# A change to a kernel

A Trainium2 kernel in raw Bass for eight cores. Each change is traced through the code before it is run; then its result is given, and at the end why.

## The inputs

From the reference program:

~~~python
kernel_name = 'mk_adaln_d1_jaxref_1024_6d6243'
~~~

The reference program's inputs, by name, type and shape, before any split over the cores:

~~~text
L0_attn_x: float32 [8, 4096, 1024]
L0_attn_k1: float32 [16, 1024]
L0_attn_k2: float32 [16, 1024]
L0_attn_k3: float32 [16, 1024]
L0_attn_a1: float32 [16, 64, 1]
L0_attn_a2: float32 [16, 64, 1]
L0_attn_b1: float32 [16, 64, 1]
L0_attn_b2: float32 [16, 64, 1]
L0_attn_c: float32 [16, 64, 1]
L0_attn_value_weight: float32 [16, 1024, 64]
L0_attn_output_weight: float32 [16, 1024, 64]
L0_ffn_routing_token: float32 [1024]
L0_ffn_light_gamma: float32 [1024]
L0_ffn_light_w1: float32 [1024, 512]
L0_ffn_light_b1: float32 [512]
L0_ffn_light_w2: float32 [512, 1024]
L0_ffn_light_b2: float32 [1024]
L0_ffn_heavy_gamma: float32 [1024]
L0_ffn_heavy_w1: float32 [1024, 4096]
L0_ffn_heavy_b1: float32 [4096]
L0_ffn_heavy_w2: float32 [4096, 1024]
L0_ffn_heavy_b2: float32 [1024]
L0_c: float32 [8, 1024]
L0_wmod: float32 [1024, 6144]
~~~

## The kernel

This version passes the check below. Parts that the changes do not touch are left out, as marked.

~~~python
import numpy as np
from contextlib import ExitStack
import concourse.bass as bass
import concourse.mybir as mybir
from concourse.bass_utils import run_bass_kernel_spmd
F32 = mybir.dt.float32
BF16 = mybir.dt.bfloat16
I32 = mybir.dt.int32
AF = mybir.ActivationFunctionType
ALU = mybir.AluOpType
AX = mybir.AxisListType
IOA = bass.IndirectOffsetOnAxis
B, N, D = 8, 4096, 1024
H = 16
NCH = 32
STR = 1028
NSUP = 1024
NG = NSUP // 128
NITER = 49
NBIS = 46
DH, DL = 4096, 512
BIGF = float(1 << 20)
PIH = 1.5707963267948966
NEARLY = 17
FIX_CHUNKS, FIX_PER = 7, 7
BIS_CHUNKS, BIS_PER = 16, 3
NXS = 8
MASK_CHUNK = FIX_CHUNKS + BIS_CHUNKS
class Count:
    def __init__(self):
        self.n = 0
    def up(self):
        self.n += 1
        return 1
SEMS = (
    "consts_sp", "consts_pool", "cvec", "wm0", "wm1", "wv", "k123", "ow", "rtok",
    "mod_out", "mod_in", "iota", "gb_row", "lb2", "hb2", "lb1", "lg", "hg", "lw1", "lw2",
    "onesq", "onesqb", "hw1", "hw2_0", "hw2_1", "hw2_2", "hw2_3", "scat0", "scat1", "scat2", "goff", "hb1",
    "xg0", "xg1", "y_add", "spill", "y0", "y1",
    "silu", "modmm", "modev", "modrow_a", "modrow_b", "mabs", "modfT", "modf", "modfb", "bc_mm", "bc_ev",
    "sbr_red", "sbr_mm", "sbr_ev", "bias_mm", "bias_ev", "folded", "trig_b", "sinu", "g12", "cosv", "pmm", "pev",
    "arena", "kcol",
    "negm", "stat1", "hbf", "hbf_used", "hTe", "xproj", "vals", "proj_read", "cr", "dx", "pe2x", "p2c", "p2e",
    "cv", "vals_read", "cum", "tot", "carry", "t1", "den_read", "rden", "num", "outbf", "outbf_used", "oTe", "oproj",
    "xm", "negm2", "stat2", "h2b", "stat3", "sred", "st2", "z2w",
    "dve", "act",
    "gb_mm", "gb_ev", "lb2g", "hb2g", "lwf", "es_in", "es", "rt_v", "rt_t", "rt_own", "dve2",
    "l_hbf", "l_tp", "l_hT", "l_w1", "l_gel", "l_tp2", "l_oT", "l_w2", "l_xo", "hw1f", "hw2f", "slots",
    "h_hbf", "h_tp", "h_hT", "h_w1", "h_gel", "h_tp2", "h_oT", "h_w2", "h_ev",
)
def build():
    nc = bass.Bass("TRN2", target_bir_lowering=False)
    T = {}
    S = {}
    with ExitStack() as ctx:
        _declare(nc, ctx, T)
        for name in SEMS:
            S[name] = ctx.enter_context(nc.semaphore(name))
        for k in range(NXS):
            S["x", k] = ctx.enter_context(nc.semaphore(f"x{k}"))
        with nc.Block() as block:
            @block.sync
            def _(e):
                sp_program(e, T, S)
            @block.scalar
            def _(e):
                act_program(e, T, S)
            @block.vector
            def _(e):
                dve_program(e, T, S, nc)
            @block.tensor
            def _(e):
                pe_program(e, T, S)
            @block.gpsimd
            def _(e):
                pool_program(e, T, S)
    return nc
def _declare(nc, ctx, T):
    def d(name, shape, dtype=F32, kind="ExternalInput"):
        T[name] = nc.dram_tensor(name, list(shape), dtype, kind=kind).ap()
    def sb(name, shape, dtype=F32):
        T[name] = ctx.enter_context(nc.sbuf_tensor(name, list(shape), dtype))[:]
    def ps(name, shape, dtype=F32):
        T[name] = ctx.enter_context(nc.psum_tensor(name, list(shape), dtype))[:]
    d("x_in", [N, D]); d("cvecF", [128, 8]); d("wmod", [D, 6 * D])
    d("WV", [D, D]); d("OW", [D, D]); d("K123", [D, 48])
    d("trigF", [128, 40])
    d("rtok", [1, D]); d("lgF", [128, 8]); d("hgF", [128, 8])
    d("lw1", [D, DL]); d("lw2", [DL, D]); d("hw1", [D, DH]); d("hw2", [DH, D])
    d("lb1", [1, DL]); d("lb2", [1, D]); d("hb1", [1, DH]); d("hb2", [1, D])
    d("c_U", [128, 128]); d("c_id", [128, 128])
    d("c_ones1", [1, 128]); d("c_ones2", [128, 128])
    d("c_rs", [4, 3 * 128]); d("c_oh3", [128, 9])
    d("c_rrow", [128, 128]); d("c_ncrow", [128, NCH]); d("c_iotaw", [128, NCH * 8], I32)
    d("y", [N, D], kind="ExternalOutput")
    d("d_mod", [1, 6 * D], kind="Internal")
    d("d_x", [N, STR], kind="Internal")
    d("d_goff", [NSUP, 8], I32, kind="Internal")
    ps("pVA", [128, 512]); ps("pVB", [128, 512]); ps("pX", [128, 512])
    ps("pCA", [128, 512]); ps("pCB", [128, 512]); ps("pCR", [128, 512])
    ps("pT", [128, 1024], BF16); ps("pTOT", [128, 512])
    sb("x", [128, NCH * STR])
    sb("WVb", [128, 8 * 1024], BF16)
    sb("OWb", [128, 8 * 1024], BF16)
    sb("K123b", [128, 8 * 48], BF16)
    sb("Ub", [128, 128], BF16)
    sb("idb", [128, 128], BF16)
    sb("ones1b", [1, 128], BF16); sb("ones1f", [1, 128], F32)
    sb("rsb", [4, 3 * 128], BF16); sb("oh3b", [128, 9], BF16)
    sb("biasrow", [1, 1072], BF16)
    sb("CB1b", [128, 1024]); sb("SBb", [128, 1024]); sb("Rb", [128, 1024])
    sb("carry_acc", [4, 512])
    sb("cvt", [128, 1024], BF16)
    sb("sbr_col", [128, 1])
    sb("p1s", [128, 512]); sb("p2s", [128, 512])
    sb("s_sb", [128, NCH]); sb("es", [128, NCH])
    sb("hbf", [128, 1024], BF16); sb("hT", [128, 1024], BF16)
    sb("crbf", [128, 16], BF16)
    sb("carry", [4, 512], BF16)
    sb("big1", [128, 2048])
    sb("outbf", [128, 1024], BF16); sb("outT", [128, 1024], BF16)
    sb("cp1", [128, 16]); sb("cpc", [128, 16]); sb("dxc", [128, 32]); sb("dx", [128, 32])
    sb("p2c", [128, 16]); sb("p2e", [128, 16]); sb("pe2x", [128, 16])
    sb("den", [128, 16]); sb("rden", [128, 16]); sb("dent", [128, 16])
    sb("bst", [128, 8]); sb("bcnt", [128, 1], BF16)
    sb("h2", [128, 1024])
    sb("tA", [128, 1]); sb("tB", [128, 1]); sb("tC", [128, 1]); sb("tD", [128, 1])
    sb("tE", [128, 1]); sb("tG", [128, 1]); sb("tH", [128, 1])
    sb("r0", [1, 8]); sb("kcol", [128, 6])
    x = T["x"]
    base = NEARLY * STR
    def xv(off, nfloat):
        assert off + nfloat <= (NCH - NEARLY) * STR, (off, nfloat)
        return x[:, base + off: base + off + nfloat]
    T["v_g1"] = xv(0, 1024)
    T["v_g2"] = xv(1024, 1024)
    T["v_sv"] = xv(2048, 256)
    T["v_cvv"] = xv(2304, 256)
    T["v_su"] = xv(2560, 128)
    T["v_cu"] = xv(2688, 128)
    T["v_rr"] = xv(2816, 128)
    T["v_ncr"] = xv(2944, 32)
    T["v_wpc"] = (xv(3072, 1024).bitcast(BF16), xv(4096, 1024).bitcast(BF16))
    T["v_GAb"] = xv(5120, 1024)
    T["v_row1"] = xv(6144, 1024)[0:1, :]
    T["v_row2"] = xv(7168, 1024)[0:1, :]
    T["v_stg"] = xv(8192, 128)[0:48, :]
    T["modrow"] = xv(8704, 6144)[0:1, :]
    T["modF"] = xv(14848, 48)
    T["modFb"] = xv(14896, 24).bitcast(BF16)
    T["trigp"] = xv(14920, 40)
    T["tF3"] = T["p2s"][:, 96:128]
    T["slot_i32"] = T["p2s"][:, 384:416].bitcast(I32)
    T["eqb"] = T["p2s"][:, 416:432].bitcast(BF16)
    T["supb"] = T["p2s"][:, 432:448].bitcast(BF16)
    T["rowP"] = T["p2s"][:, 448:480][0:1, :]
    T["rowQ"] = T["p2s"][:, 480:512][0:1, :]
    T["hb2gb"] = T["carry_acc"][:, 0:512].bitcast(BF16)[0:1, :]
    T["tF"] = T["p1s"][:, 416:448]
    T["tF2"] = T["p1s"][:, 448:480]
    T["t1v"] = T["big1"][:, 0:1024]
    T["t2v"] = T["big1"][:, 1024:2048]
    T["z2"] = T["big1"][:, 1024:2048]
    T["z2a"] = T["big1"][:, 0:1024]
    T["hb1bA"] = T["Rb"][:, 0:1024].bitcast(BF16)[0:1, :]
    T["hb1bB"] = T["big1"][:, 0:1024].bitcast(BF16)[0:1, :]
    T["iotaw"] = T["p1s"][:, 0:256].bitcast(I32)
    T["msk"] = T["p1s"][:, 256:288]
    T["gehi"] = T["p1s"][:, 288:320]
    T["eqm"] = T["p1s"][:, 320:352]
    T["msup"] = T["p1s"][:, 384:416]
    T["goff"] = T["p2s"][:, 0:NG * 8].bitcast(I32)
    T["lb1b"] = T["p2s"][:, 128:384].bitcast(BF16)[0:1, :]
    T["cvA"] = T["cvt"][:, 0:512]
    T["cvB"] = T["cvt"][:, 512:1024]
    T["GBb2"] = T["Rb"]
    T["lb2gb"] = T["biasrow"][0:1, 0:1024]
    T["v_lw1b"] = T["WVb"][:, 0:4096]
    T["v_lw2b"] = T["WVb"][:, 4096:8192]
    T["v_hw1b"] = x[:, 0:16384].bitcast(BF16)
    T["v_hw2b"] = x[:, 16448:32832].bitcast(BF16)
# ... lines 182 to 190 left out
    T["h_tps"] = (T["pT"], T["pTOTb"])
def xrow(T, c):
    return T["x"][:, c * STR: c * STR + 1024]
def pad(T, c, k):
    return T["x"][:, c * STR + 1024 + k: c * STR + 1024 + k + 1]
def heads(ap, n):
    return ap.rearrange("p (h a) -> p h a", h=n)
def per_head(ap, n):
    return ap.unsqueeze(2).to_broadcast([128, n, 64])
def sp_program(e, T, S):
# ... lines 201 to 205 left out
    for c in range(NEARLY):
        if c >= NXS:
            e.wait_ge(S["x", c % NXS], 16 * (c // NXS))
        e.dma_start(xrow(T, c), T["x_in"][c * 128:(c + 1) * 128, :]).then_inc(S["x", c % NXS], 16)
    e.wait_ge(S["modrow_a"], 2)
    e.wait_ge(S["modrow_b"], 2)
# ... lines 212 to 216 left out
    for c in range(NEARLY, NCH):
        if c >= NXS:
            e.wait_ge(S["x", c % NXS], 16 * (c // NXS))
        e.dma_start(xrow(T, c), T["x_in"][c * 128:(c + 1) * 128, :]).then_inc(S["x", c % NXS], 16)
    for c in range(NCH):
        e.wait_ge(S["st2"], c + 1)
        e.dma_start(T["d_x"][c * 128:(c + 1) * 128, :],
                    T["x"][:, c * STR:(c + 1) * STR]).then_inc(S["spill"], 16)
    e.wait_ge(S["sred"], NCH)
    e.dma_start(T["Rb"][0:1, 0:1024], T["d_mod"][0:1, 5120:6144]).then_inc(S["gb_row"], 16)
    e.dma_start(T["h2"][0:1, 0:1024], T["lb2"]).then_inc(S["lb2"], 16)
    e.dma_start(T["dx"][:, 0:8], T["lgF"]).then_inc(S["lg"], 16)
    e.dma_start(T["dx"][:, 8:16], T["hgF"]).then_inc(S["hg"], 16)
    e.dma_start(T["iotaw"], T["c_iotaw"]).then_inc(S["iota"], 16)
    e.wait_ge(S["oproj"], NCH)
# ... lines 232 to 246 left out
def pool_program(e, T, S):
# ... lines 248 to 267 left out
    for c in range(NCH):
        e.wait_ge(S["t1"], c + 1)
        e.tensor_tensor(T["t1v"], T["t1v"], T["t2v"], ALU.add).then_inc(S["num"], 1)
        e.wait_ge(S["num"], c + 1)
        e.wait_ge(S["rden"], c + 1)
        if c > 0:
            e.wait_ge(S["outbf_used"], c)
        e.tensor_tensor(heads(T["outbf"], 16), heads(T["t1v"], 16), per_head(T["rden"], 16),
                        ALU.mult).then_inc(S["outbf"], 1)
    e.wait_ge(S["sred"], NCH)
    e.dma_start(T["lb1b"], T["lb1"]).then_inc(S["lb1"], 16)
    e.wait_ge(S["vals"], NCH)
    e.dma_start(T["v_lw1b"].rearrange("p (s o) -> p s o", s=8),
                T["lw1"].rearrange("(s p) o -> p s o", p=128)).then_inc(S["lw1"], 16)
# ... lines 282 to 308 left out
    def gather(g):
        if g >= 2:
            e.wait_ge(S["h_hbf"], g - 1)
        e.indirect_dma_start(T["xg"][g % 2], None, T["d_x"],
                             IOA(T["goff"][:, g * 8: g * 8 + 1], 0)).then_inc(S[f"xg{g % 2}"], 16)
    for g in range(NG):
        gather(g)
        if g > 0:
# ... lines 317 to 319 left out
            e.indirect_dma_start(T["y"], IOA(T["goff"][:, (g - 1) * 8: (g - 1) * 8 + 1], 0),
                                 T["h_f"][(g - 1) % 2], None, compute_op=ALU.add).then_inc(S["y_add"], 16)
    e.wait_ge(S["h_ev"], NG)
    e.wait_ge(S["y_add"], 16 * (NG - 1))
    e.indirect_dma_start(T["y"], IOA(T["goff"][:, (NG - 1) * 8: (NG - 1) * 8 + 1], 0),
                         T["h_f"][(NG - 1) % 2], None, compute_op=ALU.add).then_inc(S["y_add"], 16)
def act_program(e, T, S):
    act = Count()
    mr = T["modrow"]
    row1, row2 = T["v_row1"], T["v_row2"]
    e.wait_ge(S["cvec"], 16)
    e.activation(T["hbf"][:, 0:8], T["h2"][:, 0:8], AF.Silu).then_inc(S["silu"], 1)
    for q in range(3):
        e.wait_ge(S["modmm"], 8 * (q + 1))
        for g, bank in enumerate(("pVA", "pVB", "pX", "pCA")):
            e.copy(mr[:, q * 2048 + g * 512: q * 2048 + (g + 1) * 512],
                   T[bank][0:1, :]).then_inc(S["modev"], 1)
    e.wait_ge(S["modev"], 8)
    e.sign(row1, mr[:, 2048:3072]).then_inc(S["mabs"], 1)
    e.activation(row2, mr[:, 2048:3072], AF.Abs).then_inc(S["mabs"], 1)
    e.wait_ge(S["modev"], 12)
    e.wait_ge(S["modrow_a"], 2)
    e.sign(row1, mr[:, 5120:6144]).then_inc(S["mabs"], 1)
    e.activation(row2, mr[:, 5120:6144], AF.Abs).then_inc(S["mabs"], 1)
    e.wait_ge(S["mod_in"], 16)
    e.activation(T["hT"][0:48, 0:128], T["v_stg"], AF.Copy).then_inc(S["modfT"], 1)
    e.wait_ge(S["modfT"], 2)
    e.copy(T["modF"], T["pT"][:, 0:48]).then_inc(S["modf"], 1)
    e.wait_ge(S["modf"], 1)
    e.copy(T["modFb"], T["modF"]).then_inc(S["modfb"], 1)
    for k, dst in enumerate(("CB1b", "SBb", "Rb", "v_GAb")):
        for hcol in range(2):
            e.wait_ge(S["bc_mm"], 2 * k + hcol + 1)
            e.copy(T[dst][:, hcol * 512:(hcol + 1) * 512], T["pVB"]).then_inc(S["bc_ev"], 1)
    e.wait_ge(S["sbr_mm"], 1)
    e.copy(T["sbr_col"], T["pVB"][:, 0:1]).then_inc(S["sbr_ev"], 1)
    for grp, (lo, hi) in enumerate(((0, 512), (512, 1024), (1024, 1072))):
        e.wait_ge(S["bias_mm"], grp + 1)
        e.copy(T["biasrow"][:, lo:hi], T["pCB"][0:1, 0:hi - lo]).then_inc(S["bias_ev"], 1)
    tg = T["trigp"]
    e.wait_ge(S["consts_sp"], 64)
    e.wait_ge(S["trig_b"], 1)
    e.wait_ge(S["kcol"], 1)
    n = 0
    for ser in range(2):
        acol = tg[:, 16 * ser: 16 * ser + 8]
        bcol = tg[:, 16 * ser + 8: 16 * ser + 16]
        bpi = T["dx"] if ser == 0 else T["dxc"]
        pdst = T["p1s"] if ser == 0 else T["p2s"]
        for k in range(8):
            if n > 0:
                e.wait_ge(S["g12"], n)
            e.activation(T["v_su"], T["v_rr"], AF.Sin, scale=acol[:, k:k + 1]).then_inc(S["sinu"], 1)
            e.activation(T["v_cu"], T["v_rr"], AF.Sin, bias=T["kcol"][:, 0:1],
                         scale=acol[:, k:k + 1]).then_inc(S["sinu"], 1)
            e.activation(T["v_sv"][:, k * 32:(k + 1) * 32], T["v_ncr"], AF.Sin,
                         bias=bcol[:, k:k + 1], scale=acol[:, k:k + 1])
            e.activation(T["v_cvv"][:, k * 32:(k + 1) * 32], T["v_ncr"], AF.Sin,
                         bias=bpi[:, k:k + 1], scale=acol[:, k:k + 1]).then_inc(S["cosv"], 1)
            n += 1
            for hh in range(2):
                h = 2 * k + hh
                e.wait_ge(S["pmm"], 16 * ser + h + 1)
                e.copy(pdst[:, h * 32:(h + 1) * 32], T["pX"][:, 0:32]).then_inc(S["pev"], 1)
    def second_norm(c):
        e.wait_ge(S["negm2"], c + 1)
        if c > 0:
            e.wait_ge(S["sred"], c)
        e.activation(T["z2a"], xrow(T, c), AF.Square, bias=T["tE"][:, 0:1],
                     accum_out=T["tG"][:, 0:1]).then_inc(S["act"], act.up())
        e.wait_ge(S["act"], act.n)
        e.activation(T["tG"], T["tG"], AF.Ln, scale=T["kcol"][:, 1:2],
                     bias=T["kcol"][:, 2:3]).then_inc(S["act"], act.up())
        e.wait_ge(S["act"], act.n)
        e.activation(T["tG"], T["tG"], AF.Exp, scale=T["kcol"][:, 3:4]).then_inc(S["stat2"], 1)
        e.wait_ge(S["h2b"], c + 1)
        e.activation(T["z2a"], T["h2"], AF.Square, accum_out=T["tH"][:, 0:1]).then_inc(S["act"], act.up())
        e.wait_ge(S["act"], act.n)
        e.activation(T["tH"], T["tH"], AF.Ln, bias=T["kcol"][:, 4:5]).then_inc(S["act"], act.up())
        e.wait_ge(S["act"], act.n)
        e.activation(T["tH"], T["tH"], AF.Exp, scale=T["kcol"][:, 3:4],
                     bias=T["kcol"][:, 5:6]).then_inc(S["stat3"], 1)
    def copy_out(c):
        e.wait_ge(S["outbf_used"], c + 1)
        if c > 0:
            e.wait_ge(S["oproj"], c)
        e.copy(T["outT"], T["pT"]).then_inc(S["oTe"], 1)
    for c in range(NCH):
        e.wait_ge(S["negm"], c + 1)
        if c > 0:
            e.wait_ge(S["hbf_used"], c)
        e.activation(T["hbf"], xrow(T, c), AF.Square, bias=T["tB"][:, 0:1],
                     accum_out=T["tC"][:, 0:1]).then_inc(S["act"], act.up())
        e.wait_ge(S["act"], act.n)
        e.activation(T["tC"], T["tC"], AF.Ln, scale=T["kcol"][:, 1:2],
                     bias=T["kcol"][:, 2:3]).then_inc(S["act"], act.up())
        e.wait_ge(S["act"], act.n)
        e.activation(T["tC"], T["tC"], AF.Exp, scale=T["kcol"][:, 3:4]).then_inc(S["stat1"], 1)
        e.wait_ge(S["hbf_used"], c + 1)
        if c > 0:
            e.wait_ge(S["vals"], c)
        e.copy(T["hT"], T["pT"]).then_inc(S["hTe"], 1)
        if c > 0:
            copy_out(c - 1)
        e.wait_ge(S["proj_read"], c + 1)
        if c > 0:
            e.wait_ge(S["tot"], c)
            e.wait_ge(S["rden"], c)
        e.activation(T["crbf"], T["cpc"], AF.Exp).then_inc(S["cr"], 1)
        e.activation(T["dx"], T["dxc"], AF.Exp).then_inc(S["dx"], 1)
        e.wait_ge(S["p2c"], c + 1)
        e.activation(T["p2e"], T["p2c"], AF.Exp).then_inc(S["p2e"], 1)
        if c > 0:
            second_norm(c - 1)
    copy_out(NCH - 1)
    second_norm(NCH - 1)
    for hcol in range(2):
        e.wait_ge(S["gb_mm"], hcol + 1)
        e.copy(T["GBb2"][:, hcol * 512:(hcol + 1) * 512], T["pX"]).then_inc(S["gb_ev"], 1)
    e.wait_ge(S["es_in"], 1)
    e.activation(T["es"], T["tF"], AF.Exp).then_inc(S["es"], 1)
    for c in range(NCH):
        e.wait_ge(S["l_tp"], c + 1)
        if c > 0:
            e.wait_ge(S["l_w1"], c)
        e.copy(T["hT"], T["pT"]).then_inc(S["l_hT"], 1)
        e.wait_ge(S["l_w1"], c + 1)
        e.activation(T["outbf"][:, 0:512], T["pVA"], AF.Gelu).then_inc(S["l_gel"], 1)
        e.wait_ge(S["l_tp2"], c + 1)
        if c > 0:
            e.wait_ge(S["l_w2"], c)
        e.copy(T["outT"][:, 0:512], T["pT"][:, 0:512]).then_inc(S["l_oT"], 1)
    for g in range(NG):
        e.wait_ge(S["h_tp"], g + 1)
        if g >= 2:
            e.wait_ge(S["h_w1"], 4 * (g - 1))
        e.copy(T["h_hT"][g % 2], T["pTOTb"]).then_inc(S["h_hT"], 1)
        for p in range(4):
            k = 4 * g + p
            e.wait_ge(S["h_w1"], k + 1)
            if k >= 2:
                e.wait_ge(S["h_tp2"], k - 1)
            for hcol in range(2):
                e.activation(T["h_gob"][p % 2][:, hcol * 512:(hcol + 1) * 512],
                             T["h_w1ps"][p % 2][hcol], AF.Gelu).then_inc(S["h_gel"], 1)
def routing_dve(e, T, S, nc):
    own = Count()
    tp = Count()
    bst = T["bst"]
    def count(src):
        with nc.allow_low_precision(reason="integer chunk counts, exact in bf16"):
            return e.reduce_sum(T["bcnt"], src, axis=AX.X)
    def shifts():
        for sft in (1, 2, 4, 8, 16):
            e.wait_ge(S["rt_own"], own.n)
            e.tensor_tensor(T["rowQ"][:, sft:NCH], T["rowP"][:, sft:NCH], T["rowP"][:, 0:NCH - sft], ALU.add)
            e.tensor_copy(T["rowQ"][:, 0:sft], T["rowP"][:, 0:sft]).then_inc(S["rt_own"], own.up())
            e.wait_ge(S["rt_own"], own.n)
            e.tensor_copy(T["rowP"], T["rowQ"]).then_inc(S["rt_own"], own.up())
        e.wait_ge(S["rt_own"], own.n)
# ... lines 480 to 482 left out
    for i in range(NITER):
        e.tensor_single_scalar(T["tF"], T["es"], bst[:, 5:6], ALU.min).then_inc(S["rt_own"], own.up())
        e.wait_ge(S["rt_own"], own.n)
        e.reduce_sum(bst[:, 6:7], T["tF"], axis=AX.X).then_inc(S["rt_v"], 1)
        tp.up()
        e.wait_ge(S["rt_t"], tp.n)
# ... lines 489 to 495 left out
    for i in range(NBIS):
        e.tensor_tensor(bst[:, 2:3], bst[:, 0:1], bst[:, 1:2], ALU.add).then_inc(S["rt_own"], own.up())
        e.wait_ge(S["rt_own"], own.n)
        e.tensor_scalar(bst[:, 2:3], bst[:, 2:3], 0.5, None, ALU.mult).then_inc(S["rt_own"], own.up())
# ... lines 500 to 505 left out
        e.tensor_scalar(bst[:, 3:4], T["pX"][:, 4:5], 1024.0, None, ALU.is_ge)
        e.tensor_tensor(bst[:, 4:5], bst[:, 2:3], bst[:, 0:1], ALU.subtract).then_inc(S["rt_own"], own.up())
        e.wait_ge(S["rt_own"], own.n)
        e.scalar_tensor_tensor(bst[:, 0:1], bst[:, 4:5], bst[:, 3:4], bst[:, 0:1],
                               ALU.mult, ALU.add).then_inc(S["rt_own"], own.up())
        e.wait_ge(S["rt_own"], own.n)
        e.tensor_tensor(bst[:, 4:5], bst[:, 1:2], bst[:, 2:3], ALU.subtract).then_inc(S["rt_own"], own.up())
        e.wait_ge(S["rt_own"], own.n)
        e.scalar_tensor_tensor(bst[:, 1:2], bst[:, 4:5], bst[:, 3:4], bst[:, 2:3],
                               ALU.mult, ALU.add).then_inc(S["rt_own"], own.up())
        e.wait_ge(S["rt_own"], own.n)
        yield
    e.tensor_single_scalar(T["gehi"], T["tF2"], bst[:, 1:2], ALU.is_ge)
    e.tensor_single_scalar(T["tF3"], T["tF2"], bst[:, 0:1], ALU.is_ge).then_inc(S["rt_own"], own.up())
    e.wait_ge(S["rt_own"], own.n)
    e.tensor_tensor(T["eqm"], T["tF3"], T["gehi"], ALU.subtract).then_inc(S["rt_own"], own.up())
    count(T["gehi"]).then_inc(S["rt_v"], 1)
    tp.up()
    e.wait_ge(S["rt_t"], tp.n)
    e.wait_ge(S["rt_own"], own.n)
    e.tensor_scalar(bst[:, 7:8], T["pX"][:, 4:5], -1.0, 1024.0, ALU.mult, ALU.add)
    e.tensor_copy(T["eqb"], T["eqm"]).then_inc(S["rt_v"], 1)
    tp.up()
    e.wait_ge(S["rt_t"], tp.n)
    e.tensor_copy(T["rowP"], T["pX"][0:1, 64:96]).then_inc(S["rt_own"], own.up())
    shifts()
    e.tensor_tensor(T["rowP"], T["rowP"], T["pX"][0:1, 64:96], ALU.subtract).then_inc(S["rt_v"], 1)
    tp.up()
    e.wait_ge(S["rt_t"], tp.n)
    e.tensor_tensor(T["tF3"], T["pX"][:, 32:64], T["eqm"], ALU.subtract).then_inc(S["rt_own"], own.up())
    e.wait_ge(S["rt_own"], own.n)
    e.tensor_single_scalar(T["tF3"], T["tF3"], bst[:, 7:8], ALU.is_lt).then_inc(S["rt_own"], own.up())
    e.wait_ge(S["rt_own"], own.n)
    e.tensor_tensor(T["tF3"], T["tF3"], T["eqm"], ALU.mult).then_inc(S["rt_own"], own.up())
    e.wait_ge(S["rt_own"], own.n)
    e.tensor_tensor(T["msk"], T["gehi"], T["tF3"], ALU.add).then_inc(S["rt_own"], own.up())
    e.wait_ge(S["rt_own"], own.n)
    e.tensor_copy(T["supb"], T["msk"]).then_inc(S["rt_v"], 1)
# ... lines 544 to 546 left out
    shifts()
    e.tensor_tensor(T["rowP"], T["rowP"], T["pX"][0:1, 64:96], ALU.subtract).then_inc(S["rt_v"], 1)
    tp.up()
    e.wait_ge(S["rt_t"], tp.n)
    e.tensor_tensor(T["tF3"], T["pX"][:, 32:64], T["msk"], ALU.subtract).then_inc(S["rt_own"], own.up())
    e.wait_ge(S["rt_own"], own.n)
    e.scalar_tensor_tensor(T["tF"], T["msk"], -BIGF, T["tF3"], ALU.mult, ALU.add).then_inc(S["rt_own"], own.up())
    e.wait_ge(S["rt_own"], own.n)
    e.tensor_scalar(T["tF"], T["tF"], BIGF, None, ALU.add).then_inc(S["rt_own"], own.up())
    e.wait_ge(S["rt_own"], own.n)
    e.tensor_copy(T["slot_i32"], T["tF"]).then_inc(S["slots"], 1)
# ... lines 558 to 586 left out
def routing_steps(c):
    if c < FIX_CHUNKS:
        return FIX_PER
    if c < MASK_CHUNK:
        return min(BIS_PER, NBIS - BIS_PER * (c - FIX_CHUNKS))
    return 1 if c == MASK_CHUNK else 0
def dve_program(e, T, S, nc):
    dve = Count()
    mr = T["modrow"]
    row1, row2 = T["v_row1"], T["v_row2"]
    for i, v in enumerate((PIH, 1.0 / D, 1e-5, -0.5, 1e-24, 3.4657359027997265)):
        m = e.memset(T["kcol"][:, i:i + 1], v)
    m.then_inc(S["kcol"], 1)
    for c in range(NEARLY):
        e.wait_ge(S["x", c % NXS], 16 * (c // NXS + 1))
        e.memset(T["x"][:, c * STR + 1024: (c + 1) * STR], 0.0)
    e.wait_ge(S["modev"], 4)
    e.tensor_scalar(mr[:, 1024:2048], mr[:, 1024:2048], 1.0, None, ALU.add).then_inc(S["modrow_a"], 1)
    e.wait_ge(S["mabs"], 2)
    e.tensor_scalar(row2, row2, 0.25, None, ALU.max).then_inc(S["dve"], dve.up())
    e.wait_ge(S["dve"], dve.n)
    e.tensor_mul(mr[:, 2048:3072], row1, row2).then_inc(S["modrow_a"], 1)
    e.wait_ge(S["modev"], 12)
    e.tensor_scalar(mr[:, 4096:5120], mr[:, 4096:5120], 1.0, None, ALU.add).then_inc(S["modrow_b"], 1)
    e.wait_ge(S["mabs"], 4)
    e.tensor_scalar(row2, row2, 0.25, None, ALU.max).then_inc(S["dve"], dve.up())
    e.wait_ge(S["dve"], dve.n)
    e.tensor_mul(mr[:, 5120:6144], row1, row2).then_inc(S["modrow_b"], 1)
    e.wait_ge(S["rtok"], 16)
    e.wait_ge(S["modrow_b"], 2)
    e.tensor_mul(row2, mr[:, 3072:4096], row1).then_inc(S["dve"], dve.up())
    e.wait_ge(S["dve"], dve.n)
    e.reduce_sum(T["r0"][:, 0:1], row2, axis=AX.X).then_inc(S["sbr_red"], 1)
    e.wait_ge(S["bias_ev"], 3)
    e.wait_ge(S["modf"], 1)
    e.wait_ge(S["wv"], 16)
    for s in range(8):
        w = T["WVb"][:, s * 1024:(s + 1) * 1024]
        e.tensor_scalar(w, w, T["modF"][:, 8 + s: 9 + s], None, ALU.mult)
    e.wait_ge(S["k123"], 16)
    for s in range(8):
        w = T["K123b"][:, s * 48:(s + 1) * 48]
        e.tensor_scalar(w, w, T["modF"][:, 8 + s: 9 + s], None, ALU.mult).then_inc(S["folded"], 1)
    e.wait_ge(S["ow"], 16)
    e.wait_ge(S["bc_ev"], 8)
    for s in range(8):
        w = T["OWb"][:, s * 1024:(s + 1) * 1024]
        e.tensor_tensor(w, w, T["v_GAb"], ALU.mult).then_inc(S["folded"], 1)
    tg = T["trigp"]
    e.wait_ge(S["consts_sp"], 64)
    e.tensor_scalar(T["dx"][:, 0:8], tg[:, 8:16], PIH, None, ALU.add)
    e.tensor_scalar(T["dxc"][:, 0:8], tg[:, 24:32], PIH, None, ALU.add).then_inc(S["trig_b"], 1)
    for ser in range(2):
        for k in range(8):
            n = 8 * ser + k
            if ser == 1:
                e.wait_ge(S["pev"], 2 * n)
            e.wait_ge(S["sinu"], 2 * n + 1)
            e.tensor_scalar(T["v_g1"][:, k * 128:(k + 1) * 128], T["v_su"], tg[:, 32 + k:33 + k], None, ALU.mult)
            e.wait_ge(S["sinu"], 2 * n + 2)
            e.tensor_scalar(T["v_g2"][:, k * 128:(k + 1) * 128], T["v_cu"], tg[:, 32 + k:33 + k],
                            None, ALU.mult).then_inc(S["g12"], 1)
    e.wait_ge(S["pev"], 32)
    e.wait_ge(S["sbr_ev"], 1)
    e.wait_ge(S["modfb"], 1)
    e.wait_ge(S["folded"], 16)
    e.engine_nop().then_inc(S["arena"], 1)
    for c in range(NEARLY, NCH):
        e.wait_ge(S["x", c % NXS], 16 * (c // NXS + 1))
        e.memset(T["x"][:, c * STR + 1024: (c + 1) * STR], 0.0)
    e.memset(T["carry"], 0.0)
    e.memset(T["carry_acc"], 0.0).then_inc(S["carry"], 1)
    def first_norm(c):
        e.wait_ge(S["x", c % NXS], 16 * (c // NXS + 1))
        e.reduce_sum(T["tA"], xrow(T, c), axis=AX.X).then_inc(S["dve"], dve.up())
        e.wait_ge(S["dve"], dve.n)
        e.tensor_scalar(T["tB"], T["tA"], -1.0 / D, None, ALU.mult).then_inc(S["negm"], 1)
        e.wait_ge(S["stat1"], c + 1)
        e.wait_ge(S["negm"], c + 1)
        e.tensor_scalar(T["hbf"], xrow(T, c), T["tB"][:, 0:1], T["tC"][:, 0:1],
                        ALU.add, ALU.mult).then_inc(S["hbf"], 1)
    def running_sums(c):
        e.wait_ge(S["tot"], c + 1)
        e.wait_ge(S["carry"], c + 1)
        e.tensor_tensor(T["carry_acc"][0:3, :], T["carry_acc"][0:3, :], T["pTOT"][0:3, :],
                        ALU.add).then_inc(S["dve"], dve.up())
        e.wait_ge(S["dve"], dve.n)
        e.tensor_copy(T["carry"][0:3, :], T["carry_acc"][0:3, :]).then_inc(S["carry"], 1)
        if c > 0:
            e.wait_ge(S["outbf"], c)
            e.wait_ge(S["sred"], c)
        e.wait_ge(S["pe2x"], c + 1)
        e.tensor_tensor(heads(T["t1v"][:, 0:512], 8), heads(T["pCA"], 8),
                        per_head(T["pe2x"][:, 0:8], 8), ALU.mult)
        e.tensor_tensor(heads(T["t1v"][:, 512:1024], 8), heads(T["pCB"], 8),
                        per_head(T["pe2x"][:, 8:16], 8), ALU.mult).then_inc(S["t1"], 1)
        e.tensor_tensor(T["den"], T["pCR"][:, 0:16], T["pe2x"], ALU.mult).then_inc(S["den_read"], 1)
        e.wait_ge(S["den_read"], c + 1)
        e.tensor_tensor(T["dent"], T["den"], T["dx"][:, 0:16], ALU.add).then_inc(S["dve"], dve.up())
        e.wait_ge(S["dve"], dve.n)
        e.reciprocal(T["rden"], T["dent"]).then_inc(S["rden"], 1)
    def projections(c):
        e.wait_ge(S["xproj"], c + 1)
        e.tensor_tensor(T["cp1"], T["pCA"][:, 0:16], T["p1s"][:, c::NCH], ALU.add).then_inc(S["dve"], dve.up())
        e.wait_ge(S["dve"], dve.n)
        e.tensor_scalar(T["cpc"], T["cp1"], -20.0, 20.0, ALU.max, ALU.min)
        e.tensor_scalar(T["dxc"], T["pCA"][:, 16:48], -20.0, 20.0, ALU.max, ALU.min).then_inc(S["proj_read"], 1)
        e.tensor_scalar(T["p2c"], T["p2s"][:, c::NCH], -20.0, 20.0, ALU.max, ALU.min).then_inc(S["p2c"], 1)
        e.wait_ge(S["p2e"], c + 1)
        e.wait_ge(S["dx"], c + 1)
        e.tensor_mul(T["pe2x"], T["p2e"], T["dx"][:, 16:32]).then_inc(S["pe2x"], 1)
        e.wait_ge(S["vals"], c + 1)
        e.wait_ge(S["cr"], c + 1)
        e.tensor_tensor(heads(T["cvA"], 8), heads(T["pVA"], 8), per_head(T["crbf"][:, 0:8], 8), ALU.mult)
        e.tensor_tensor(heads(T["cvB"], 8), heads(T["pVB"], 8), per_head(T["crbf"][:, 8:16], 8),
                        ALU.mult).then_inc(S["cv"], 1)
        if c > 0:
            e.wait_ge(S["num"], c)
        e.tensor_tensor(heads(T["t2v"][:, 0:512], 8), heads(T["pVA"], 8),
                        per_head(T["dx"][:, 0:8], 8), ALU.mult)
        e.tensor_tensor(heads(T["t2v"][:, 512:1024], 8), heads(T["pVB"], 8),
                        per_head(T["dx"][:, 8:16], 8), ALU.mult).then_inc(S["vals_read"], 1)
    def second_norm(c):
        xc = xrow(T, c)
        e.wait_ge(S["oproj"], c + 1)
        e.tensor_tensor(xc[:, 0:512], xc[:, 0:512], T["pX"], ALU.add)
        e.tensor_tensor(xc[:, 512:1024], xc[:, 512:1024], T["pCR"], ALU.add).then_inc(S["xm"], 1)
        e.wait_ge(S["xm"], c + 1)
        e.reduce_sum(T["tD"], xc, axis=AX.X).then_inc(S["dve"], dve.up())
        e.wait_ge(S["dve"], dve.n)
        e.tensor_scalar(T["tE"], T["tD"], -1.0 / D, None, ALU.mult).then_inc(S["negm2"], 1)
        e.wait_ge(S["stat2"], c + 1)
        e.tensor_copy(pad(T, c, 0), T["tG"])
        e.wait_ge(S["negm2"], c + 1)
        e.tensor_copy(pad(T, c, 1), T["tE"])
        e.tensor_scalar(T["z2a"], xc, T["tE"][:, 0:1], T["tG"][:, 0:1], ALU.add, ALU.mult).then_inc(S["z2w"], 1)
        e.wait_ge(S["z2w"], c + 1)
        e.tensor_tensor(T["h2"], T["z2a"], T["CB1b"], ALU.mult).then_inc(S["dve"], dve.up())
        e.wait_ge(S["dve"], dve.n)
        e.tensor_tensor(T["h2"], T["h2"], T["SBb"], ALU.add).then_inc(S["h2b"], 1)
        e.wait_ge(S["stat3"], c + 1)
        e.tensor_copy(pad(T, c, 2), T["tH"]).then_inc(S["st2"], 1)
        e.wait_ge(S["h2b"], c + 1)
        e.tensor_tensor(T["z2a"], T["h2"], T["Rb"], ALU.mult).then_inc(S["dve"], dve.up())
        e.wait_ge(S["dve"], dve.n)
        e.reduce_sum(T["tD"], T["z2a"], axis=AX.X).then_inc(S["sred"], 1)
        e.wait_ge(S["sred"], c + 1)
        e.tensor_tensor(T["s_sb"][:, c:c + 1], T["tD"], T["sbr_col"], ALU.add).then_inc(S["dve"], dve.up())
    for c in range(NCH):
        first_norm(c)
        if c > 0:
            running_sums(c - 1)
        projections(c)
        if c > 0:
            second_norm(c - 1)
    running_sums(NCH - 1)
    second_norm(NCH - 1)
    e.wait_ge(S["lb2"], 16)
    e.wait_ge(S["gb_ev"], 2)
    e.tensor_tensor(T["lb2gb"], T["h2"][0:1, 0:1024], T["GBb2"][0:1, 0:1024], ALU.mult).then_inc(S["lb2g"], 1)
    e.wait_ge(S["dve"], dve.n)
    e.tensor_scalar(T["tF"], T["s_sb"], 64.0, None, ALU.min).then_inc(S["es_in"], 1)
    e.wait_ge(S["hb2"], 16)
    e.tensor_tensor(T["hb2gb"], T["h2"][0:1, 0:1024], T["GBb2"][0:1, 0:1024], ALU.mult).then_inc(S["hb2g"], 1)
    e.wait_ge(S["lw1"], 16)
    e.wait_ge(S["lg"], 16)
    for s in range(8):
        w = T["v_lw1b"][:, s * 512:(s + 1) * 512]
        e.tensor_scalar(w, w, T["dx"][:, s:s + 1], None, ALU.mult)
    e.wait_ge(S["lw2"], 16)
    for s in range(4):
        w = T["v_lw2b"][:, s * 1024:(s + 1) * 1024]
        e.tensor_tensor(w, w, T["GBb2"], ALU.mult).then_inc(S["lwf"], 1)
    e.wait_ge(S["hb2g"], 1)
    routing = routing_dve(e, T, S, nc)
    for c in range(NCH):
        for _ in range(routing_steps(c)):
            next(routing, None)
        xc = xrow(T, c)
        z = T["t1v"] if c % 2 == 0 else T["t2v"]
        e.tensor_tensor(T["den"][:, 0:1], pad(T, c, 0), pad(T, c, 2), ALU.mult).then_inc(S["dve2"], 1)
        e.wait_ge(S["dve2"], 3 * c + 1)
        if c >= 2:
            e.wait_ge(S["y0" if c % 2 == 0 else "y1"], 16 * (c // 2))
        e.tensor_scalar(z, xc, pad(T, c, 1), T["den"][:, 0:1], ALU.add, ALU.mult).then_inc(S["dve2"], 1)
        e.wait_ge(S["dve2"], 3 * c + 2)
        e.tensor_tensor(T["h2"], z, T["CB1b"], ALU.mult).then_inc(S["dve2"], 1)
        e.wait_ge(S["dve2"], 3 * c + 3)
        if c > 0:
            e.wait_ge(S["l_tp"], c)
        e.scalar_tensor_tensor(T["hbf"], T["SBb"], pad(T, c, 2), T["h2"],
                               ALU.mult, ALU.add).then_inc(S["l_hbf"], 1)
        e.wait_ge(S["l_w2"], c + 1)
        e.tensor_tensor(z[:, 0:512], xc[:, 0:512], T["pCA"], ALU.add)
        e.tensor_tensor(z[:, 512:1024], xc[:, 512:1024], T["pCB"], ALU.add).then_inc(S["l_xo"], 1)
        if 17 <= c <= 24:
            s = c - 17
# ... lines 784 to 786 left out
            w = T["v_hw1b"][:, s * 4096:(s + 1) * 4096]
            e.tensor_scalar(w, w, T["dx"][:, 8 + s: 9 + s], None, ALU.mult).then_inc(S["hw1f"], 1)
    for p in range(4):
        e.wait_ge(S[f"hw2_{p}"], 16)
# ... lines 791 to 794 left out
    def prepare(g):
# ... lines 796 to 801 left out
        e.tensor_scalar(T["z2"], xg[:, 0:1024], xg[:, 1025:1026], T["rden"][:, 0:1],
                        ALU.add, ALU.mult).then_inc(S["dve2"], 1)
        e.wait_ge(S["dve2"], 3 * NCH + 3 * g + 2)
        e.tensor_tensor(T["h2"], T["z2"], T["CB1b"], ALU.mult).then_inc(S["dve2"], 1)
        e.wait_ge(S["dve2"], 3 * NCH + 3 * g + 3)
        if g > 0:
            e.wait_ge(S["h_tp"], g)
        e.scalar_tensor_tensor(T["hbf"], T["SBb"], xg[:, 1026:1027], T["h2"],
                               ALU.mult, ALU.add).then_inc(S["h_hbf"], 1)
    for g in range(NG):
        prepare(g)
# ... lines 813 to 824 left out
def pe_program(e, T, S):
    e.wait_ge(S["silu"], 1)
    for q in range(3):
        for s8 in range(8):
# ... lines 829 to 832 left out
            for g, bank in enumerate(("pVA", "pVB", "pX", "pCA")):
                m = e.matmul(T[bank][0:1, :], T["hbf"][:, s8:s8 + 1],
                             T["v_wpc"][k % 2][:, g * 512:(g + 1) * 512], start=(s8 == 0), stop=(s8 == 7))
            m.then_inc(S["modmm"], 1)
# ... lines 837 to 879 left out
    def cumulate(c):
        e.wait_ge(S["cv"], c + 1)
        e.wait_ge(S["carry"], c + 1)
        e.wait_ge(S["proj_read"], c + 1)
        e.matmul(T["pCA"], T["Ub"], T["cvA"], start=True, stop=False)
        e.matmul(T["pCA"], T["rsb"][:, 0:128], T["carry"], start=False, stop=True)
# ... lines 886 to 895 left out
    def project(c):
        e.wait_ge(S["hbf"], c + 1)
        if c >= 2:
            e.wait_ge(S["oTe"], c - 1)
        elif c == 1:
            e.wait_ge(S["hTe"], c)
        for j in range(8):
            m = e.transpose(T["pT"][:, j * 128:(j + 1) * 128], T["hbf"][:, j * 128:(j + 1) * 128], T["idb"])
        m.then_inc(S["hbf_used"], 1)
        e.wait_ge(S["hTe"], c + 1)
        if c > 0:
            e.wait_ge(S["t1"], c)
# ... lines 908 to 911 left out
        e.matmul(T["pCA"][:, 0:48], T["ones1b"], T["biasrow"][:, 1024:1072],
                 start=False, stop=True).then_inc(S["xproj"], 1)
        for j in range(8):
            e.matmul(T["pVA"], T["hT"][:, j * 128:(j + 1) * 128],
# ... lines 916 to 919 left out
        e.matmul(T["pVB"], T["ones1b"], T["biasrow"][:, 512:1024],
                 start=False, stop=True).then_inc(S["vals"], 1)
    def out_project(c):
        e.wait_ge(S["outbf"], c + 1)
# ... lines 924 to 960 left out
    for c in range(NCH):
# ... lines 962 to 966 left out
        for j in range(8):
            m = e.transpose(T["pT"][:, j * 128:(j + 1) * 128], T["hbf"][:, j * 128:(j + 1) * 128], T["idb"])
        m.then_inc(S["l_tp"], 1)
        e.wait_ge(S["l_hT"], c + 1)
# ... lines 971 to 990 left out
    def hb1slice(p):
        if p < 2:
            return T["hb1bA"][:, p * 1024:(p + 1) * 1024]
        return T["hb1bB"][:, (p - 2) * 1024:(p - 1) * 1024]
# ... lines 995 to 1034 left out
    for g in range(NG):
# ... lines 1036 to 1038 left out
        for j in range(8):
            m = e.transpose(T["pTOTb"][:, j * 128:(j + 1) * 128], T["hbf"][:, j * 128:(j + 1) * 128], T["idb"])
        m.then_inc(S["h_tp"], 1)
        e.wait_ge(S["h_hT"], g + 1)
# ... lines 1043 to 1049 left out
def _host_inputs(inputs, core):
# ... lines 1051 to 1056 left out
    WV = vw.transpose(1, 0, 2).reshape(D, H * 64)
    OW = ow.transpose(0, 2, 1).reshape(H * 64, D)
    K123 = np.concatenate([k1.T, k2.T, k3.T], axis=1)
    def fmaj(v):
        return f(np.asarray(v, np.float32).reshape(8, 128).T)
    def hpf(v):
        v = np.asarray(v, np.float32).reshape(H, 64)
        out = np.empty((128, 8), np.float32)
        for k in range(8):
            out[0:64, k] = v[2 * k]
            out[64:128, k] = v[2 * k + 1]
        return out
    trigF = np.concatenate([hpf(inputs["L0_attn_a1"]), hpf(inputs["L0_attn_b1"]),
                            hpf(inputs["L0_attn_a2"]), hpf(inputs["L0_attn_b2"]),
                            hpf(inputs["L0_attn_c"])], axis=1)
    r = (np.arange(128, dtype=np.float64) / (N - 1)).astype(np.float32)
    cg = ((128.0 * np.arange(NCH, dtype=np.float64)) / (N - 1)).astype(np.float32)
# ... lines 1074 to 1080 left out
    return {
# ... lines 1082 to 1104 left out
        "c_ncrow": f(np.broadcast_to(cg, (128, NCH)).copy()),
        "c_iotaw": f(np.repeat(tok[:, :, None], 8, axis=2).reshape(128, NCH * 8)),
    }
def kernel(**inputs):
    nc = build()
    in_maps = [_host_inputs(inputs, core) for core in range(B)]
    res = run_bass_kernel_spmd(nc, in_maps, core_ids=list(range(B)))
    out = np.stack([np.asarray(res.results[i]["y"]) for i in range(B)], axis=0)
    return out.astype(np.float32)
~~~

## The check

Each version is built for the chip and then run in the instruction-level simulator with its race detector on. The run must end, and the outputs must be finite and agree with the reference within bounds. A version can fail by a data race, a semaphore race, a deadlock, NaN or inf, wrong values, a read of memory that it has not written, or a refusal by the build. The simulator fills memory that was never written with NaN and refuses most reads of bytes that still belong to an earlier tile. The race detector takes semaphore waits and drains, with what follows from them, as order. Queue order serves between TensorE's matmuls and transposes, except in the row-tile case below; on another engine it does not order a compute instruction's write after an earlier compute instruction's read, whatever the distance. It also counts as data races, when nothing orders them, two engines on one PSUM bank and 32-partition quadrant, reads included; two matmuls from different row tiles of one tiling mode into one bank and quadrant; and two Pool instructions in which different Q7 cores both read or both write the same 16 partitions, the cores being counted from each operand's start partition. A wait on an engine's compute instruction covers its earlier compute instructions. Most reads of SBUF or PSUM bytes last written under another tensor's name are refused, padding included.

## Change 1, to the kernel above

~~~diff
--- before.py
+++ after.py
@@ -40,7 +40,7 @@
     "silu", "modmm", "modev", "modrow_a", "modrow_b", "mabs", "modfT", "modf", "modfb", "bc_mm", "bc_ev",
     "sbr_red", "sbr_mm", "sbr_ev", "bias_mm", "bias_ev", "folded", "trig_b", "sinu", "g12", "cosv", "pmm", "pev",
     "arena", "kcol",
-    "negm", "stat1", "hbf", "hbf_used", "hTe", "xproj", "vals", "proj_read", "cr", "dx", "pe2x", "p2c", "p2e",
+    "negm", "stat1", "var2", "hbf", "hbf_used", "hTe", "xproj", "vals", "proj_read", "cr", "dx", "pe2x", "p2c", "p2e",
     "cv", "vals_read", "cum", "tot", "carry", "t1", "den_read", "rden", "num", "outbf", "outbf_used", "oTe", "oproj",
     "xm", "negm2", "stat2", "h2b", "stat3", "sred", "st2", "z2w",
     "dve", "act",
@@ -127,6 +127,8 @@
     sb("tA", [128, 1]); sb("tB", [128, 1]); sb("tC", [128, 1]); sb("tD", [128, 1])
     sb("tE", [128, 1]); sb("tG", [128, 1]); sb("tH", [128, 1])
     sb("r0", [1, 8]); sb("kcol", [128, 6])
+    T["bn1"] = T["bn2"] = T["dent"][:, 0:12]
+    T["mv1"] = T["mv2"] = T["dent"][:, 12:14]
     x = T["x"]
     base = NEARLY * STR
     def xv(off, nfloat):
@@ -382,17 +384,13 @@
                 e.wait_ge(S["pmm"], 16 * ser + h + 1)
                 e.copy(pdst[:, h * 32:(h + 1) * 32], T["pX"][:, 0:32]).then_inc(S["pev"], 1)
     def second_norm(c):
-        e.wait_ge(S["negm2"], c + 1)
-        if c > 0:
-            e.wait_ge(S["sred"], c)
-        e.activation(T["z2a"], xrow(T, c), AF.Square, bias=T["tE"][:, 0:1],
-                     accum_out=T["tG"][:, 0:1]).then_inc(S["act"], act.up())
-        e.wait_ge(S["act"], act.n)
-        e.activation(T["tG"], T["tG"], AF.Ln, scale=T["kcol"][:, 1:2],
-                     bias=T["kcol"][:, 2:3]).then_inc(S["act"], act.up())
+        e.wait_ge(S["var2"], c + 1)
+        e.activation(T["tG"], T["tD"], AF.Ln, bias=T["kcol"][:, 2:3]).then_inc(S["act"], act.up())
         e.wait_ge(S["act"], act.n)
         e.activation(T["tG"], T["tG"], AF.Exp, scale=T["kcol"][:, 3:4]).then_inc(S["stat2"], 1)
         e.wait_ge(S["h2b"], c + 1)
+        if c > 0:
+            e.wait_ge(S["sred"], c)
         e.activation(T["z2a"], T["h2"], AF.Square, accum_out=T["tH"][:, 0:1]).then_inc(S["act"], act.up())
         e.wait_ge(S["act"], act.n)
         e.activation(T["tH"], T["tH"], AF.Ln, bias=T["kcol"][:, 4:5]).then_inc(S["act"], act.up())
@@ -406,13 +404,7 @@
         e.copy(T["outT"], T["pT"]).then_inc(S["oTe"], 1)
     for c in range(NCH):
         e.wait_ge(S["negm"], c + 1)
-        if c > 0:
-            e.wait_ge(S["hbf_used"], c)
-        e.activation(T["hbf"], xrow(T, c), AF.Square, bias=T["tB"][:, 0:1],
-                     accum_out=T["tC"][:, 0:1]).then_inc(S["act"], act.up())
-        e.wait_ge(S["act"], act.n)
-        e.activation(T["tC"], T["tC"], AF.Ln, scale=T["kcol"][:, 1:2],
-                     bias=T["kcol"][:, 2:3]).then_inc(S["act"], act.up())
+        e.activation(T["tC"], T["tA"], AF.Ln, bias=T["kcol"][:, 2:3]).then_inc(S["act"], act.up())
         e.wait_ge(S["act"], act.n)
         e.activation(T["tC"], T["tC"], AF.Exp, scale=T["kcol"][:, 3:4]).then_inc(S["stat1"], 1)
         e.wait_ge(S["hbf_used"], c + 1)
@@ -658,13 +650,20 @@
     e.memset(T["carry_acc"], 0.0).then_inc(S["carry"], 1)
     def first_norm(c):
         e.wait_ge(S["x", c % NXS], 16 * (c // NXS + 1))
-        e.reduce_sum(T["tA"], xrow(T, c), axis=AX.X).then_inc(S["dve"], dve.up())
+        xc = xrow(T, c)
+        e.bn_stats(T["bn1"][:, 0:6], xc[:, 0:512])
+        e.bn_stats(T["bn1"][:, 6:12], xc[:, 512:1024]).then_inc(S["dve"], dve.up())
         e.wait_ge(S["dve"], dve.n)
-        e.tensor_scalar(T["tB"], T["tA"], -1.0 / D, None, ALU.mult).then_inc(S["negm"], 1)
+        e.bn_aggr(T["mv1"], T["bn1"]).then_inc(S["dve"], dve.up())
+        e.wait_ge(S["dve"], dve.n)
+        e.tensor_copy(T["tB"], T["mv1"][:, 0:1])
+        e.tensor_copy(T["tA"], T["mv1"][:, 1:2]).then_inc(S["negm"], 1)
         e.wait_ge(S["stat1"], c + 1)
         e.wait_ge(S["negm"], c + 1)
-        e.tensor_scalar(T["hbf"], xrow(T, c), T["tB"][:, 0:1], T["tC"][:, 0:1],
-                        ALU.add, ALU.mult).then_inc(S["hbf"], 1)
+        if c > 0:
+            e.wait_ge(S["hbf_used"], c)
+        e.tensor_scalar(T["hbf"], xc, T["tB"][:, 0:1], T["tC"][:, 0:1],
+                        ALU.subtract, ALU.mult).then_inc(S["hbf"], 1)
     def running_sums(c):
         e.wait_ge(S["tot"], c + 1)
         e.wait_ge(S["carry"], c + 1)
@@ -712,9 +711,13 @@
         e.tensor_tensor(xc[:, 0:512], xc[:, 0:512], T["pX"], ALU.add)
         e.tensor_tensor(xc[:, 512:1024], xc[:, 512:1024], T["pCR"], ALU.add).then_inc(S["xm"], 1)
         e.wait_ge(S["xm"], c + 1)
-        e.reduce_sum(T["tD"], xc, axis=AX.X).then_inc(S["dve"], dve.up())
+        e.bn_stats(T["bn2"][:, 0:6], xc[:, 0:512])
+        e.bn_stats(T["bn2"][:, 6:12], xc[:, 512:1024]).then_inc(S["dve"], dve.up())
         e.wait_ge(S["dve"], dve.n)
-        e.tensor_scalar(T["tE"], T["tD"], -1.0 / D, None, ALU.mult).then_inc(S["negm2"], 1)
+        e.bn_aggr(T["mv2"], T["bn2"]).then_inc(S["dve"], dve.up())
+        e.wait_ge(S["dve"], dve.n)
+        e.tensor_copy(T["tD"], T["mv2"][:, 1:2]).then_inc(S["var2"], 1)
+        e.tensor_scalar(T["tE"], T["mv2"][:, 0:1], -1.0, None, ALU.mult).then_inc(S["negm2"], 1)
         e.wait_ge(S["stat2"], c + 1)
         e.tensor_copy(pad(T, c, 0), T["tG"])
         e.wait_ge(S["negm2"], c + 1)
~~~

### Trace

**Step 1. Hunks in order.**
- SEMS: adds "var2".
- `_declare`: `bn1`/`bn2` both name `dent[:, 0:12]`; `mv1`/`mv2` both name `dent[:, 12:14]`. No new memory.
- ACT `second_norm`: the Square over `xrow` with its waits on `negm2` and `sred` goes. Ln now reads `tD` after `var2`. The `sred` wait moves before the Square of `h2`.
- ACT main loop: the Square into `hbf` and its `hbf_used` wait go; Ln reads `tA`.
- DVE `first_norm`: bn_stats, bn_aggr, copies to `tB` and `tA`, a new `hbf_used` wait, subtract in place of add.
- DVE `second_norm`: bn_stats, bn_aggr, variance to `tD` (`var2`), negated mean to `tE` (`negm2`).

**Step 2. Semaphore count and `var2`.** The SEMS tuple holds well over a hundred names and the x ring adds 8, below the 256 the Trainium skill gives per core. `var2` rises once per chunk, from one DVE instruction, and ACT waits for c+1: 1 for chunk 0, 32 for chunk 31. Only one increment can satisfy each wait.

**Step 3. Shapes and operands.** `dent` is [128, 16] fp32, so 12 statistics plus 2 results fit. Each bn_stats takes 512 fp32 and writes 6; bn_aggr takes 12 and writes 2. All operands are SBUF and start at partition 0. The Trainium skill does not give the operand rules of these two instructions; nothing printed conflicts with equal halves of 512. All bytes carry the name `dent`, so no read crosses tensor names.

**Step 4. Arithmetic.** Is the sign right? `tB` now holds +mean and the op is `ALU.subtract, ALU.mult`, giving (x − mean)·rstd. `tE` is mean·(−1), and its consumers, `pad(T, c, 1)` and the z2a tensor_scalar, still add. The old Ln had scale 1/D on a sum of squares with bias 1e-5; the new Ln takes the variance with unit scale and the same bias `kcol[:, 2:3]`. The values match if bn_aggr yields mean and population variance, in that order.

**Step 5. RAW inside `first_norm`.** The second bn_stats increments `dve`; the wait on dve.n covers the first as well. bn_aggr increments `dve` and is waited on. The copies to `tB` and `tA` then read `mv1`. `negm` sits on the later copy and covers both. ACT waits `negm` c+1 before reading `tA`; DVE waits `negm` c+1 before reading `tB`.

**Step 6. Sharing `dent`: can two lifetimes overlap?** DVE order in trip c is first_norm(c), running_sums(c−1), projections(c), second_norm(c−1). In-order issue does not order a write after a read here, so each reuse needs a wait.
- first_norm(c) to running_sums(c−1): bn_aggr's read ended at the dve wait, and the `mv1` copies ended at the `negm` wait. The full write of `dent` follows.
- running_sums(c−1) to second_norm(c−1): `e.reciprocal(T["rden"], T["dent"])` reads, and DVE itself does not wait on `rden`. bn_stats will overwrite 0:12. Trip 1: reciprocal(0) makes `rden` 1; ACT trip 1 waits `rden` ≥ 1 before the Exp that increments `dx` to 2; projections(1) waits `dx` ≥ 2. That orders it. Trip 16 does the same with `rden` 16 and `dx` 17.
- The last trip lacks projections: running_sums(31), then second_norm(31). Its first wait is `oproj` 32. `out_project` waits `outbf` c+1 = 32, and Pool produces that outbf only after `e.wait_ge(S["rden"], c + 1)` = 32. The PE lines up to the `oproj` increment are left out, but that wait is printed ahead of them. Reciprocal is therefore complete.
- second_norm(c−1) to first_norm(c+1): bn_aggr was waited on through dve; the two `mv2` readers are covered by `wait_ge(S["negm2"], …)`.

No uncovered reuse appears.

**Step 7. Scalars `tA`, `tB`, `tC`.** `tA` now has an ACT reader. first_norm(c) rewrites it after the DVE waited `stat1` c in the previous trip; that Exp comes after Ln, whose `act` increment ACT waits on. `tB` is read by the hbf tensor_scalar of c−1; projections(c−1) waits `xproj` c, and PE project begins with `hbf` ≥ c. `tC` is rewritten by ACT after `negm` c+1, which covers the earlier DVE reader of chunk c−1.

**Step 8. Scalars `tD`, `tE`, `tG`.** `tD` receives the variance; its previous reader is the `s_sb` add, which increments `dve`. A later first_norm or running_sums waits on a higher dve.n, the last trip included: running_sums(31) waits after its carry add. ACT reads `tD` after `var2`. DVE next writes `tD` with reduce_sum, after `stat2`, which follows that Ln. `tE` no longer has an ACT reader; its DVE readers of the prior chunk precede `z2w`, which is waited on. `tG` is rewritten by ACT after `var2` c+1, which covers the prior pad copy and z2a tensor_scalar.

**Step 9. The removed ACT waits.** `hbf_used` c guarded ACT's write of `hbf`; ACT no longer writes it. DVE now makes the only write in the loop, after `wait_ge(S["hbf_used"], c)`. For c = 0 the old contents came from Silu and were read by the modulation matmuls; DVE passed `modev` ≥ 12, which follows `modmm` 24. ACT still waits `hbf_used` c+1 before copying pT.

**Step 10. `z2a` on big1.** ACT's only write is the Square of `h2`, after `h2b` c+1 and `sred` c. `h2b` covers the DVE product that read z2a. DVE's z2a tensor_scalar of chunk c must follow Pool's reads of `t1v`: `oproj` c+1 implies `outbf` c+1. It must also follow ACT's write of c−1: `stat3` c was waited on. DVE's `h2*Rb` write waits `stat3` c+1. All three hold.

**Step 11. Deadlock.** Trip 0: DVE raises `negm` 1, ACT raises `stat1` 1, DVE writes `hbf`, PE transposes. Trip 1: DVE's new wait `hbf_used` ≥ 1 was met before `xproj` 1. Near the end of trip 1, ACT second_norm(0) waits `var2` 1, which DVE raises after projections(1); those need only ACT's `dx` 2 and `p2e` 2, issued earlier. The moved `sred` wait refers to the previous chunk, already past on DVE. No cycle.

**Step 12. Unseen lines.** Parts of project, out_project and prepare are left out; the printed uses of `dent` lie in `_declare` and running_sums only. Routing takes a top 1024, so rounding could move a borderline token, but variance stays in fp32 here.

**Step 13. Forecast.** The riskiest new access is bn_stats over `dent` after reciprocal's read. It is closed by `e.wait_ge(S["dx"], c + 1)` with ACT's `rden` wait, and on the last chunk by `oproj` through Pool's `rden` wait. No fault was found; what remains is unstated operand rules of the statistics instructions and slight rounding. A pass is expected.

Verdict before the run: it passes the check (chance of passing: 88 in 100).

### Result

The version passed the check. It also gave the right result on a Trainium2 chip.

## Why change 1 passed

A near version deadlocked:

~~~text
DeadlockException: Deadlock detected!
simulate(): machine quiescent with 5 timeline(s) still parked — deadlock:
  Core 0: DVE is stuck at I-1842 (EventSemaphore, just before kernel.py:661): stat1 (Sem164) is 0 and must be >= 1. Nothing found on this core adds to it.
  Core 0: ACT is stuck at I-462 (EventSemaphore, just before kernel.py:409): hbf_used (Sem167) is 0 and must be >= 1. PE I-6236 (Matmult, kernel.py:902) would add 1, but comes 8 instructions after I-6228, where PE is stuck; 31 more instructions would add to it.
[cut]
~~~

From that version to this one:

~~~diff
--- before.py
+++ after.py
@@ -404,4 +404,8 @@
         e.copy(T["outT"], T["pT"]).then_inc(S["oTe"], 1)
     for c in range(NCH):
+        e.wait_ge(S["negm"], c + 1)
+        e.activation(T["tC"], T["tA"], AF.Ln, bias=T["kcol"][:, 2:3]).then_inc(S["act"], act.up())
+        e.wait_ge(S["act"], act.n)
+        e.activation(T["tC"], T["tC"], AF.Exp, scale=T["kcol"][:, 3:4]).then_inc(S["stat1"], 1)
         e.wait_ge(S["hbf_used"], c + 1)
         if c > 0:
~~~

The easiest place to break this version is the ACT main loop. The change deletes the Square into `hbf` there, but the same block also produces `stat1`. DVE's `first_norm` stops at `e.wait_ge(S["stat1"], c + 1)` before it writes `hbf`.

The near version lacks all four lines: the `negm` wait, the Ln of `tA`, the `act` wait, and the Exp that ends in `.then_inc(S["stat1"], 1)`. Its message shows the result. DVE I-1842 needs `stat1` at least 1, and "Nothing found on this core adds to it". ACT I-462 has gone straight to `hbf_used`, which PE I-6236 would raise, but PE is parked at I-6228. That is likely its wait for `hbf`, which DVE has not written; the message does not name that semaphore.

In this version ACT runs after `negm` c+1, increments `stat1`, and only then waits for `hbf_used` c+1. DVE can therefore write `hbf` and PE can transpose it. The deciding rule comes from code and message: every awaited count needs an incrementing instruction that its own waiter does not hold back.

The reused `dent` also holds. ACT's `rden` wait before the `dx` increment orders the reciprocal's read before `bn2` is written. For chunk 31, Pool's `rden` wait and `oproj` do so.

The trace in hindsight. The forecast was right. Step 11 decided the deadlock question: "DVE raises `negm` 1, ACT raises `stat1` 1, DVE writes `hbf`, PE transposes" is the chain that the near version breaks.

Step 11 is false in "those need only ACT's `dx` 2 and `p2e` 2": projections(1) also waits for `cr` 2 and, through `xproj` and `vals`, for `hTe` 2. ACT issues these before its second_norm(0) too, so no cycle follows.

Steps 3 and 4 rested on a guess about bn_stats and bn_aggr. The pass settles those operands and the result order for the simulator, and the right result on the chip does so there. Neither settles population against sample variance: over 1024 values the two differ by about one part in a thousand, which the bounds may not show. For these inputs the pass also shows that the rounding of step 12 leaves the outputs within the bounds.

To carry over. When a change replaces part of a cross-engine statistic, list every semaphore that the edited block raises as well as those it waits on, and check that each remaining wait still has a producer issued before its own engine blocks on the consumer's result.
